# A change to a kernel

A Trainium2 kernel in Tile for eight cores. Each change is traced through the code before it is run; then its result is given, and at the end why.

## The inputs

From the reference program:

~~~python
kernel_name = 'mk_early_fusion_d1_tok_img1024_r4_20f143'
~~~

The reference program's inputs, by name, type and shape, before any split over the cores:

~~~text
x: bfloat16 [16, 256, 64, 2]
txt: bfloat16 [16, 128, 256]
L0_tok_log_dt: bfloat16 [256]
L0_tok_inv_A_real: bfloat16 [256, 64]
L0_tok_A_imag: bfloat16 [256, 64]
L0_tok_B_ri: bfloat16 [256, 64, 2]
L0_attn_rby: bfloat16 [3]
L0_attn_Wq: bfloat16 [256, 256]
L0_attn_bq: bfloat16 [256]
L0_attn_Wk: bfloat16 [256, 256]
L0_attn_bk: bfloat16 [256]
L0_attn_Wv: bfloat16 [256, 256]
L0_attn_bv: bfloat16 [256]
L0_attn_Wo: bfloat16 [256, 256]
L0_attn_bo: bfloat16 [256]
L0_attn_ln_gamma: bfloat16 [256]
L0_attn_ln_beta: bfloat16 [256]
L0_ffn_shared_up: bfloat16 [2, 128, 256]
L0_ffn_shared_down: bfloat16 [2, 256, 128]
L0_ffn_routed_up: bfloat16 [16, 128, 256]
L0_ffn_routed_down: bfloat16 [16, 256, 128]
L0_ffn_router_w: bfloat16 [16, 256]
~~~

## The kernel

This version passes the check below. Parts that the changes do not touch are left out, as marked.

~~~python
import math
import numpy as np
import concourse.bass as bass
import concourse.tile as tile
from concourse import mybir
from concourse.masks import make_identity
F32 = mybir.dt.float32
BF = mybir.dt.bfloat16
ACT = mybir.ActivationFunctionType
ALU = mybir.AluOpType
AX = mybir.AxisListType
ALL = ("core_a", "core_b", "hbm")
GROUPS = [list(range(8))]
S = 384
# ... lines 15 to 23 left out
def _pos_table():
# ... lines 25 to 31 left out
    t = pos[:, :, None] / den[None, None, :] / (2 * math.pi)
    return np.repeat(t, 2, axis=2).astype(np.float32)
MROW = np.zeros((128, 4), np.float32)
AMASK = np.where(np.arange(128) % 32 >= 16, 0x7FFF, 0xFFFF).astype(np.uint16).reshape(128, 1)
# ... lines 36 to 38 left out
def kernel(tc, ins, outs):
    nc = tc.nc
    out = outs[0]
    with (
        tc.sbuf_pool(name="const", bufs=1) as cp,
        tc.psum_pool(name="ps", bufs=2) as pp,
    ):
        with tc.sbuf_pool(name="early", bufs=1) as ep:
            st = _early(tc, nc, ins, cp, ep, pp)
        with tc.sbuf_pool(name="work", bufs=2, reuse_waits="tile") as wp:
            _late(tc, nc, out, cp, wp, pp, st)
def _early(tc, nc, ins, cp, ep, pp):
    V, A, G, T = nc.vector, nc.scalar, nc.gpsimd, nc.tensor
    def ps2(dtype=F32):
        if dtype == F32:
            return pp.tile([128, 2, 512], F32, tag="s", name="pss")
        return pp.tile([128, 2, 1024], BF, tag="s", name="psz")
    def psc():
        return pp.tile([128, 512], F32, tag="c", name="psc")
    def ps(dtype=F32):
        if dtype == F32:
            return pp.tile([128, 512], F32, tag="a", name="psa")
        return pp.tile([128, 1024], BF, tag="a", name="psb")
    idb = cp.tile([128, 128], BF, name="idb")
    make_identity(nc, idb[:])
    prm = ep.tile([16, 2, 128], BF, name="prm")
    nc.sync.dma_start(out=prm[:, 0, :], in_=ins["L0_tok_inv_A_real"][:, :].rearrange("(g h) n -> g (h n)", h=2))
    ldt = ep.tile([16, 2], BF, name="ldt")
    nc.sync.dma_start(out=ldt[:], in_=ins["L0_tok_log_dt"][:].rearrange("(g h) -> g h", h=2))
    nc.sync.dma_start(out=prm[:, 1, :], in_=ins["L0_tok_A_imag"][:, :].rearrange("(g h) n -> g (h n)", h=2))
    bri = ep.tile([16, 128, 2], BF, name="bri")
    nc.sync.dma_start(out=bri[:], in_=ins["L0_tok_B_ri"][:, :, :].rearrange("(g h) n r -> g (h n) r", h=2))
    ctn = ep.tile([128, 4, 128], BF, name="ctn")
    nc.sync.dma_start(out=ctn[:], in_=ins["x"][:, :, :, :].rearrange("c (m f) n r -> (c m) f (n r)", f=4))
    wrm = cp.tile([1, 2], F32, name="wrm")
    V.memset(wrm[:], 0.0)
    A.activation(wrm[:], wrm[:], ACT.Exp)
    wn = {}
    for nm in ("Wq", "Wk", "Wv", "Wo"):
        w = ep.tile([128, 2, 256], BF, name="n" + nm)
        nc.sync.dma_start(out=w[:], in_=ins["L0_attn_" + nm][:, :].rearrange("(o p) i -> p o i", p=128))
        wn[nm] = w
    bqn = ep.tile([8, 32], BF, name="bqn")
    nc.sync.dma_start(out=bqn[:], in_=ins["L0_attn_bq"][:].rearrange("(o d) -> o d", o=8))
    ams = cp.tile([128, 1], mybir.dt.uint16, name="ams")
    amsd = nc.inline_tensor(AMASK, name="amsd")
    nc.sync.dma_start(out=ams[:], in_=amsd[:, :])
    msk = cp.tile([128, 4], F32, name="msk")
    mskd = nc.inline_tensor(MROW, name="mskd")
    nc.sync.dma_start(out=msk[:], in_=mskd[:, :])
    rby = cp.tile([128, 3], BF, name="rby")
    nc.sync.dma_start(out=rby[:], in_=ins["L0_attn_rby"][:].partition_broadcast(128))
    t0 = ep.tile([128, 3, 256], F32, name="t0")
    post = nc.inline_tensor(_pos_table(), name="postab")
    nc.sync.dma_start(out=t0[:], in_=post[:, :, :])
    txt = cp.tile([128, 2, 256], BF, name="txt")
    nc.sync.dma_start(out=txt[:], in_=ins["txt"][:, :, :].rearrange("b p d -> p b d"))
    bc = {}
    for nm in ("bv", "bo", "ln_gamma", "ln_beta"):
        w = cp.tile([128, 256], BF, name="c" + nm)
        nc.sync.dma_start(out=w[:], in_=ins["L0_attn_" + nm][:].partition_broadcast(128))
        bc[nm] = w
    rwn = ep.tile([16, 256], BF, name="rwn")
    nc.sync.dma_start(out=rwn[:], in_=ins["L0_ffn_router_w"][:, :])
    upn = cp.tile([128, 18, 256], BF, name="upn")
    dnn = cp.tile([128, 18, 2, 128], BF, name="dnn")
    nc.sync.dma_start(out=upn[:, 0:2, :], in_=ins["L0_ffn_shared_up"][:, :, :].rearrange("r e h -> e r h"))
    nc.sync.dma_start(out=dnn[:, 0:2, :, :], in_=ins["L0_ffn_shared_down"][:, :, :].rearrange("r (u p) e -> p r u e", p=128))
    ruv = ins["L0_ffn_routed_up"][:, :, :].rearrange("r e h -> e r h")
    rdv = ins["L0_ffn_routed_down"][:, :, :].rearrange("r (u p) e -> p r u e", p=128)
    for q in range(4):
        nc.sync.dma_start(out=upn[:, 2 + 4 * q : 6 + 4 * q, :], in_=ruv[:, 4 * q : 4 * q + 4, :])
        nc.sync.dma_start(out=dnn[:, 2 + 4 * q : 6 + 4 * q, :, :], in_=rdv[:, 4 * q : 4 * q + 4, :, :])
    ldb = ep.tile([16, 2, 64], BF, name="ldb")
    G.tensor_copy(ldb[:], ldt[:].unsqueeze(2).to_broadcast([16, 2, 64]))
    pkp = ps2(BF)
    pin = [prm[:, 0, :], ldb[:].rearrange("g h n -> g (h n)"), prm[:, 1, :], bri[:, :, 0], bri[:, :, 1]]
    for i, ap in enumerate(pin):
        T.transpose(pkp[:, 0, 16 * i : 16 * i + 16], ap, idb[0:16, 0:16])
    pv = pkp[:, 0, 0:80].rearrange("p (a g) -> p a g", g=16)
    ex = ep.tile([128, 2, 16], F32, name="ex")
    A.activation(ex[:], pv[:, 0:2, :], ACT.Exp)
    B2 = ep.tile([128, 2, 16], F32, name="B2")
    A.mul(B2[:], pv[:, 3:5, :], 2.0)
    P = ep.tile([128, 2, 17, 16], F32, name="P")
    U = ep.tile([128, 2, 16], F32, name="U")
    sq = ep.tile([128, 2, 16], F32, name="sq")
    V.scalar_tensor_tensor(U[:, 0, :], ex[:, 0, :], -0.5, ex[:, 1, :], ALU.mult, ALU.mult)
    V.scalar_tensor_tensor(U[:, 1, :], pv[:, 2, :], 0.5, ex[:, 1, :], ALU.mult, ALU.mult)
    V.tensor_mul(sq[:], U[:], U[:])
    V.tensor_add(sq[:, 0, :], sq[:, 0, :], sq[:, 1, :])
    V.scalar_tensor_tensor(sq[:, 1, :], U[:, 0, :], -2.0, sq[:, 0, :], ALU.mult, ALU.add)
    V.tensor_scalar(sq[:, 1, :], sq[:, 1, :], 1.0, None, ALU.add)
    V.tensor_scalar(sq[:, 0, :], sq[:, 0, :], -1.0, 1.0, ALU.mult, ALU.add)
    V.reciprocal(sq[:, 1, :], sq[:, 1, :])
    V.tensor_mul(P[:, 0, 1, :], sq[:, 0, :], sq[:, 1, :])
    V.scalar_tensor_tensor(P[:, 1, 1, :], U[:, 1, :], 2.0, sq[:, 1, :], ALU.mult, ALU.mult)
    ctp = ps2(BF)
    cv = ctp[:].rearrange("p a f -> p (a f)")[:, 0:512].rearrange("p (r u f) -> p r u f", r=2, u=2)
    for r in range(2):
        for u in range(2):
            for h in range(2):
                T.transpose(cv[64 * h : 64 * h + 64, r, u, :], ctn[:, u * 2 + h, r::2], idb[:])
    ct = ep.tile([128, 16, 2, 16], BF, name="ct")
    for r in range(2):
        A.mul(
            ct[:, :, r, :].rearrange("p (m u) c -> p u m c", u=2),
            cv[:, r].rearrange("p u (c m) -> p u m c", c=16),
            1.0 - 2.0 * r,
        )
    Yb = ep.tile([128, 16, 2, 2, 4, 16], BF, name="Yb")
    G1 = ep.tile([128, 4, 16], F32, name="G1")
    G2 = ep.tile([128, 4, 2, 16], F32, name="G2")
    def products(eng, a, t):
        if t == 0:
            in1 = G1[:, a, :].unsqueeze(2).unsqueeze(3).to_broadcast([128, 16, 2, 16])
        else:
            in1 = G2[:, a].rearrange("p r g -> p g r").unsqueeze(3).to_broadcast([128, 16, 2, 16])
        return eng.tensor_mul(Yb[:, :, t, :, a, :], ct[:], in1)
    G.tensor_copy(G1[:, 0, :], B2[:, 0, :])
    G.tensor_copy(G2[:, 0, 1, :], B2[:, 1, :])
    G.tensor_scalar(G2[:, 0, 0, :], B2[:, 1, :], -1.0, None, ALU.mult)
    products(G, 0, 0)
    products(G, 0, 1)
    Pb = ep.tile([128, 2, 64, 16], BF, name="Pb")
    V.memset(Pb[:, 0, 0:1, :], 1.0)
# ... lines 165 to 171 stand in the diff
        zi = P[:, 1:2, n : n + 1, :].to_broadcast([128, 2, n, 16])
        V.tensor_mul(m1[:, :, 0:n, :], src, zr)
        V.tensor_mul(m2[:, :, 0:n, :], src, zi)
# ... lines 175 to 180 stand in the diff
    def zsq(o, z):
        q = zt[:, 0, 0]
        V.tensor_mul(q, z, z)
        V.scalar_tensor_tensor(o[:, 1, :], z[:, 0, :], 2.0, z[:, 1, :], ALU.mult, ALU.mult)
        V.tensor_sub(o[:, 0, :], q[:, 0, :], q[:, 1, :])
    def zmul(o, z, w, n):
        a, b_ = zt[:, 0, 0:n], zt[:, 1, 0:n]
        V.tensor_mul(a, z, w[:, 0:1, :].unsqueeze(1).to_broadcast([128, n, 2, 16]))
        V.tensor_mul(b_, z, w[:, 1:2, :].unsqueeze(1).to_broadcast([128, n, 2, 16]))
        V.tensor_sub(o[0], a[:, :, 0, :], b_[:, :, 1, :])
        V.tensor_add(o[1], a[:, :, 1, :], b_[:, :, 0, :])
    zsq(ZZ[:, 0], P[:, :, 16, :])
    zsq(ZZ[:, 1], ZZ[:, 0])
    zsq(ZZ[:, 2], ZZ[:, 1])
    zmul((ZZ[:, 3:4, 0, :], ZZ[:, 3:4, 1, :]), ZZ[:, 1:2], ZZ[:, 2], 1)
    zmul((G1[:, 1:4, :], G2[:, 1:4, 1, :]), ZZ[:, 1:4], B2[:], 3)
# ... lines 197 to 202 stand in the diff
    V.tensor_mul(b2[:], Pb[:, :, 1:32, :], z32[:, 1:2, :].unsqueeze(2).to_broadcast([128, 2, 31, 16]))
# ... lines 204 to 231 stand in the diff
        for c2 in range(2):
            for h in range(2):
                tot += cc.remote_dma_broadcast_einops(
                    hk[:, c2, h, :],
                    Ks[64 * h + c2 : 64 * h + 64 : 2].rearrange("p g b -> p (g b)"),
                    remote_sem=cc.sems[0],
                    rearrange="R (a S) (g b) -> S (R g) (a b)",
                    sizes={"a": 4, "g": 16, "b": 64},
# ... lines 240 to 263 stand in the diff
    gam = cp.tile([128, 256], F32, name="gam")
    G.tensor_scalar(gam[:], bc["ln_gamma"][:], scl[:, 3:4], None, ALU.mult)
    wT = {}
    for nm in ("Wk", "Wq"):
        w = cp.tile([128, 2, 16, 32], BF, name="t" + nm)
        if nm == "Wk":
            V.memset(w[:], 0.0)
        p = ps(BF)
        for o in range(2):
            for i in range(2):
                T.transpose(p[:, i * 256 + o * 128 : i * 256 + o * 128 + 128], wn[nm][:, o, i * 128 : i * 128 + 128], idb[:])
        for i in range(2):
            pv = p[:, i * 256 : i * 256 + 256].rearrange("p (h d) -> p h d", d=16)
            A.copy(w[:, i, :, 0:16], pv)
            if nm == "Wq":
                A.copy(w[:, i, :, 16:32], pv)
        wT[nm] = w
    for nm in ("Wv", "Wo"):
        w = cp.tile([128, 2, 256], BF, name="t" + nm)
        p = ps(BF)
        for o in range(2):
            for i in range(2):
                T.transpose(p[:, i * 256 + o * 128 : i * 256 + o * 128 + 128], wn[nm][:, o, i * 128 : i * 128 + 128], idb[:])
        A.copy(w[:].rearrange("p i o -> p (i o)"), p[:, 0:512])
        wT[nm] = w
    bq2 = ep.tile([8, 2, 2, 16], BF, name="bq2")
    G.tensor_copy(bq2[:], bqn[:].rearrange("o (h d) -> o h d", h=2).unsqueeze(2).to_broadcast([8, 2, 2, 16]))
    bcol = cp.tile([128, 4], F32, name="bcol")
    p = ps(BF)
    for u in range(2):
        T.transpose(p[64 * u : 64 * u + 64, 0:8], bq2[:].rearrange("o h r d -> o (h r d)"), idb[0:8, 0:8])
    for u in range(2):
        V.tensor_copy(bcol[64 * u : 64 * u + 64, :], p[64 * u : 64 * u + 64, u:8:2])
    onesb = cp.tile([128, 128], BF, name="onesb")
    V.memset(onesb[:], 1.0)
    hpw = cp.tile([128, 4], F32, name="hpw")
    G.memset(hpw[:, 0:3], -0.5)
    G.memset(hpw[:, 3:4], 0.5)
    wsq = ep.tile([128, 512], F32, name="wsq")
    wac = ep.tile([128, 1], F32, name="wac")
    wab = ep.tile([128, 1], BF, name="wab")
    cc1 = cp.tile([128, 1], F32, name="cc1")
    A.activation(wsq[:], wn["Wk"][:].rearrange("p o i -> p (o i)"), ACT.Square, accum_out=wac[:])
    V.tensor_scalar(wab[:], wac[:], 1.0 / 256.0, None, ALU.mult)
    p = ps()
    T.matmul(p[:, 0:1], lhsT=onesb[:], rhs=wab[:], start=True, stop=True)
    V.tensor_copy(cc1[:], p[:, 0:1])
    G.tensor_tensor(cc1[:], cc1[:], hpw[:, 3:4], ALU.pow)
    G.tensor_tensor(cc1[:], cc1[:], msk[:, 1:2], ALU.mult)
    rw = cp.tile([128, 2, 16], BF, name="rw")
    p = ps(BF)
    for i in range(2):
        T.transpose(p[:, 16 * i : 16 * i + 16], rwn[:, 128 * i : 128 * i + 128], idb[0:16, 0:16])
    V.tensor_copy(rw[:].rearrange("p i e -> p (i e)"), p[:, 0:32])
    sel = cp.tile([128, 16, 128], BF, name="sel")
    G.tensor_copy(sel[:], idb[:, 0:16].unsqueeze(2).to_broadcast([128, 16, 128]))
    return dict(
        txt=txt, hk=hk, pe=pe, pebo=pebo, bc=bc, scl=scl, gam=gam, wT=wT, bcol=bcol, cc1=cc1, rw=rw, upn=upn, dnn=dnn,
        idb=idb, onesb=onesb, hpw=hpw, msk=msk, ams=ams, sel=sel, ps=ps, ps2=ps2, psc=psc,
    )
def _late(tc, nc, out, cp, wp, pp, st_):
    V, A, G, T = nc.vector, nc.scalar, nc.gpsimd, nc.tensor
    txt, hk, pe, pebo, bc, scl, gam, wT, bcol, cc1, rw, upn, dnn, idb, onesb, hpw, msk, ams, sel, ps, ps2, psc = (
# ... lines 327 to 376 stand in the diff
                T.matmul(
                    kbp[:, g : g + 1],
                    lhsT=wT["Wk"][:, i, 4 * g : 4 * g + 4, :].rearrange("p h d -> p (h d)"),
                    rhs=xmb[:, i : i + 1],
                    start=(g == 0 and i == 0),
                    stop=(i == 1),
                    skip_group_check=True,
# ... lines 384 to 406 stand in the diff
                T.matmul(
# ... lines 408 to 414 stand in the diff
                ALU.mult,
# ... lines 416 to 423 stand in the diff
                sp = ps2()
                for d in range(2):
                    h = hp * 2 + d
# ... lines 427 to 434 stand in the diff
                V.reduce_max(mx[:, t, 2 * hp : 2 * hp + 2], sp[:, :, 0:S], axis=AX.X)
        ng = wp.tile([128, 3, 16], BF, name="ng", bufs=1)
        V.tensor_copy(ng[:], mx[:])
        np_ = ps(BF)
        for t in range(3):
            T.transpose(np_[0:16, t * 128 : t * 128 + 128], ng[:, t, :], idb[:])
# ... lines 441 to 650 stand in the diff
~~~

## The check

Each version is built for the chip and then run in the instruction-level simulator with its race detector on. The run must end, and the outputs must be finite and agree with the reference within bounds. A version can fail by a data race, a semaphore race, a deadlock, NaN or inf, wrong values, a read of memory that it has not written, or a refusal by the build. The simulator fills memory that was never written with NaN and refuses most reads of bytes that still belong to an earlier tile. Tile gives a tile its slot at its first write; tiles of one tag take their slots in the order in which the code first writes them, while other ready work may be reordered; a deadlock over slots is found when the kernel is built.

## Change 1, to the kernel above

~~~diff
--- before.py
+++ after.py
@@ -165,7 +165,7 @@
     V.memset(Pb[:, 1, 0:1, :], 0.0)
     m1 = ep.tile([128, 2, 16, 16], F32, name="m1")
     m2 = ep.tile([128, 2, 16, 16], F32, name="m2")
-    for k in range(5):
+    def level(k):
         n = 1 << k
         src = P[:, :, 1 : n + 1, :]
         zr = P[:, 0:1, n : n + 1, :].to_broadcast([128, 2, n, 16])
@@ -175,6 +175,8 @@
         dst = (P if n < 16 else Pb)[:, :, n + 1 : 2 * n + 1, :]
         V.tensor_sub(dst[:, 0], m1[:, 0, 0:n, :], m2[:, 1, 0:n, :])
         V.tensor_add(dst[:, 1], m1[:, 1, 0:n, :], m2[:, 0, 0:n, :])
+    for k in range(4):
+        level(k)
     A.copy(Pb[:, :, 1:17, :], P[:, :, 1:17, :])
     ZZ = ep.tile([128, 4, 2, 16], F32, name="ZZ")
     zt = ep.tile([128, 2, 3, 2, 16], F32, name="zt")
@@ -197,6 +199,7 @@
     V.tensor_scalar(G2[:, 1:4, 0, :], G2[:, 1:4, 1, :], -1.0, None, ALU.mult)
     z32 = ep.tile([128, 2, 16], BF, name="z32")
     V.tensor_copy(z32[:], ZZ[:, 0])
+    level(4)
     b1 = ep.tile([128, 2, 31, 16], BF, name="b1")
     b2 = ep.tile([128, 2, 31, 16], BF, name="b2")
     V.tensor_mul(b1[:], Pb[:, :, 1:32, :], z32[:, 0:1, :].unsqueeze(2).to_broadcast([128, 2, 31, 16]))
@@ -204,28 +207,33 @@
     V.tensor_sub(Pb[:, 0, 33:64], b1[:, 0], b2[:, 1])
     V.tensor_add(Pb[:, 1, 33:64], b1[:, 1], b2[:, 0])
     products(G, 1, 0)
-    products(V, 1, 1)
     products(V, 2, 0)
-    products(G, 2, 1)
     products(V, 3, 0)
+    products(G, 1, 1)
+    products(V, 2, 1)
     last = products(V, 3, 1)
     Ks = ep.tile([128, 16, 64], BF, name="Ks")
     kps = [ps2(), ps2()]
-    kvs = [k[:].rearrange("p a (g b) -> p (a g) b", b=64) for k in kps]
-    for u in range(2):
-        for g in range(8 * u, 8 * u + 8):
-            for q, (t, r, w) in enumerate(((0, 0, 0), (1, 1, 0), (0, 1, 1), (1, 0, 1))):
-                for h in range(2):
-                    r0 = 64 * h
-                    T.matmul(
-                        kvs[h][r0 : r0 + 64, g, :],
-                        lhsT=Yb[r0 : r0 + 64, g, t, r].rearrange("p a c -> p (a c)"),
-                        rhs=Pb[r0 : r0 + 64, w, :, g],
-                        start=(q == 0),
-                        stop=(q == 3),
-                    )
-        A.copy(Ks[0:64, 8 * u : 8 * u + 8], kvs[0][0:64, 8 * u : 8 * u + 8])
-        V.tensor_copy(Ks[64:128, 8 * u : 8 * u + 8], kvs[1][64:128, 8 * u : 8 * u + 8])
+    for t in range(2):
+        for u in range(2):
+            kv = kps[u][:].rearrange("p a (g b) -> p a g b", b=64)
+            for g in range(8):
+                for q, (t_, r, w) in enumerate(((0, 0, 0), (0, 1, 1), (1, 1, 0), (1, 0, 1))):
+                    if t_ != t:
+                        continue
+                    for h in range(2):
+                        r0 = 64 * h
+                        T.matmul(
+                            kv[r0 : r0 + 64, h, g, :],
+                            lhsT=Yb[r0 : r0 + 64, 8 * u + g, t, r].rearrange("p a c -> p (a c)"),
+                            rhs=Pb[r0 : r0 + 64, w, :, 8 * u + g],
+                            start=(q == 0 and g == 0),
+                            stop=(q == 3),
+                            skip_group_check=True,
+                        )
+            if t == 1:
+                A.copy(Ks[0:64, 8 * u : 8 * u + 8], kv[0:64, 0])
+                V.tensor_copy(Ks[64:128, 8 * u : 8 * u + 8], kv[64:128, 1])
     hk = cp.tile([128, 2, 2, 256], BF, name="hk")
     with tc.collective(replica_groups=GROUPS, shared_outs=[hk[:]], sems=1) as cc:
         tot = 0
@@ -240,24 +248,26 @@
                 ) or 16
         cc.wait_inc(cc.sems[0], tot, acquire=[hk[:]])
     scl = cp.tile([128, 8], F32, name="scl")
-    with tc.issue_after(last.ins):
-        V.tensor_scalar(scl[:, 0:1], rby[:, 2:3], 0.1 * math.sin(2.0 * math.pi * 0.25), 1.0, ALU.mult, ALU.add)
-        V.reciprocal(scl[:, 0:1], scl[:, 0:1])
-        V.tensor_scalar(scl[:, 1:2], rby[:, 0:1], 0.1, 1.0, ALU.mult, ALU.add)
-        V.scalar_tensor_tensor(scl[:, 2:3], rby[:, 1:2], 0.05, scl[:, 1:2], ALU.mult, ALU.add)
-        V.scalar_tensor_tensor(scl[:, 2:3], rby[:, 2:3], 0.15, scl[:, 2:3], ALU.mult, ALU.add)
-        V.tensor_scalar(scl[:, 2:3], scl[:, 2:3], 0.25, None, ALU.mult)
-        V.scalar_tensor_tensor(scl[:, 3:4], rby[:, 2:3], 0.05, scl[:, 1:2], ALU.mult, ALU.add)
-        V.tensor_scalar(scl[:, 4:5], rby[:, 1:2], 1e-6, 1e-5, ALU.mult, ALU.add)
-        V.tensor_scalar(scl[:, 5:6], rby[:, 2:3], 0.1 * math.sin(2.0 * math.pi * 0.5), 1.0, ALU.mult, ALU.add)
-        V.memset(scl[:, 6:7], 1e-5)
-        pe = cp.tile([128, 3, 256], F32, name="pe")
-        pebo = cp.tile([128, 3, 256], F32, name="pebo")
-        V.tensor_scalar(t0[:], t0[:], scl[:, 0:1], None, ALU.mult)
-        V.tensor_scalar(t0[:, :, 1::2], t0[:, :, 1::2], 0.25, None, ALU.add)
-        BIG = 12582912.0
-        V.tensor_scalar(pe[:], t0[:], BIG, BIG, ALU.add, ALU.subtract)
-        V.tensor_sub(t0[:], t0[:], pe[:])
+    G.tensor_scalar(scl[:, 0:1], rby[:, 2:3], 0.1 * math.sin(2.0 * math.pi * 0.25), 1.0, ALU.mult, ALU.add)
+    V.reciprocal(scl[:, 0:1], scl[:, 0:1])
+    G.tensor_scalar(scl[:, 1:2], rby[:, 0:1], 0.1, 1.0, ALU.mult, ALU.add)
+    G.tensor_scalar(scl[:, 7:8], rby[:, 1:2], 0.05, None, ALU.mult)
+    G.tensor_add(scl[:, 2:3], scl[:, 7:8], scl[:, 1:2])
+    G.tensor_scalar(scl[:, 7:8], rby[:, 2:3], 0.15, None, ALU.mult)
+    G.tensor_add(scl[:, 2:3], scl[:, 7:8], scl[:, 2:3])
+    G.tensor_scalar(scl[:, 2:3], scl[:, 2:3], 0.25, None, ALU.mult)
+    G.tensor_scalar(scl[:, 7:8], rby[:, 2:3], 0.05, None, ALU.mult)
+    G.tensor_add(scl[:, 3:4], scl[:, 7:8], scl[:, 1:2])
+    G.tensor_scalar(scl[:, 4:5], rby[:, 1:2], 1e-6, 1e-5, ALU.mult, ALU.add)
+    G.tensor_scalar(scl[:, 5:6], rby[:, 2:3], 0.1 * math.sin(2.0 * math.pi * 0.5), 1.0, ALU.mult, ALU.add)
+    G.memset(scl[:, 6:7], 1e-5)
+    pe = cp.tile([128, 3, 256], F32, name="pe")
+    pebo = cp.tile([128, 3, 256], F32, name="pebo")
+    G.tensor_scalar(t0[:], t0[:], scl[:, 0:1], None, ALU.mult)
+    G.tensor_scalar(t0[:, :, 1::2], t0[:, :, 1::2], 0.25, None, ALU.add)
+    BIG = 12582912.0
+    G.tensor_scalar(pe[:], t0[:], BIG, BIG, ALU.add, ALU.subtract)
+    G.tensor_sub(t0[:], t0[:], pe[:])
     A.activation(pe[:], t0[:], ACT.Sin, scale=6.283185)
     A.activation(wrm[:], wrm[:], ACT.Exp)
     G.tensor_add(pebo[:], pe[:], bc["bo"][:].unsqueeze(1).to_broadcast([128, 3, 256]))
@@ -327,50 +337,67 @@
         st_[k]
         for k in "txt hk pe pebo bc scl gam wT bcol cc1 rw upn dnn idb onesb hpw msk ams sel ps ps2 psc".split()
     )
-    QT = cp.tile([128, 4, 2 * S], BF, name="QT")
-    KT = cp.tile([128, 4, 2 * S], BF, name="KT")
-    Vp = cp.tile([128, 2, 3, 16, 17], BF, name="Vp")
-    V.memset(Vp[:, :, :, :, 16:17], 1.0)
-    xr = cp.tile([128, 2, 3, 256], F32, name="xr")
-    hb = cp.tile([128, 2, 3, 256], F32, name="hb")
-    h2 = cp.tile([128, 2, 3, 256], F32, name="h2")
+    QT = [cp.tile([128, 4, S], BF, name="QT%d" % b) for b in range(2)]
+    KT = [cp.tile([128, 4, S], BF, name="KT%d" % b) for b in range(2)]
+    Vp = [cp.tile([128, 3, 16, 17], BF, name="Vp%d" % b) for b in range(2)]
+    xr = [cp.tile([128, 3, 256], F32, name="xr%d" % b) for b in range(2)]
+    hb = [cp.tile([128, 3, 256], F32, name="hb%d" % b) for b in range(2)]
+    h2 = [cp.tile([128, 3, 256], F32, name="h2%d" % b) for b in range(2)]
+    xb1 = [cp.tile([128, 3, 256], BF, name="xb1%d" % b) for b in range(2)]
+    xT2 = [cp.tile([128, 2, S], BF, name="xT2%d" % b) for b in range(2)]
+    osb = [cp.tile([128, 3, 256], BF, name="osb%d" % b) for b in range(2)]
+    gB = [cp.tile([128, 16, S], BF, name="gB%d" % b) for b in range(2)]
+    gd = [nc.dram_tensor("gd%d" % b, [16, S], BF) for b in range(2)]
+    sums = cp.tile([128, 2, 3, 16], F32, name="sums")
     upT = cp.tile([128, 18, 2, 128], BF, name="upT")
     dnT = cp.tile([128, 18, 256], BF, name="dnT")
-    xb1 = cp.tile([128, 2, 3, 256], BF, name="xb1")
-    xT2 = cp.tile([128, 2, 2, S], BF, name="xT2")
-    gT = cp.tile([128, 2, S], BF, name="gT")
-    gp = cp.tile([128, 2, 3, 128], BF, name="gp")
-    V.memset(gp[:], 0.0)
-    osb = cp.tile([128, 2, 3, 256], BF, name="osb")
-    sums = cp.tile([128, 2, 2, 3, 8], F32, name="sums")
+    for b in range(2):
+        V.memset(Vp[b][:, :, :, 16:17], 1.0)
     def stats(src, eps, nm):
         st = wp.tile([128, 6], F32, name="st" + nm, bufs=4)
         mv = wp.tile([128, 2], F32, name="mv" + nm, bufs=4)
         rs = wp.tile([128, 1], F32, name="rs" + nm, bufs=4)
         V.bn_stats(st[:], src)
         V.bn_aggr(mv[:], st[:])
-        V.tensor_scalar(rs[:], mv[:, 1:2], eps, None, ALU.add)
-        G.tensor_tensor(rs[:], rs[:], hpw[:, 0:1], ALU.pow)
-        return mv, rs
+        pw = G.tensor_scalar(rs[:], mv[:, 1:2], eps, -0.5, ALU.add, ALU.pow)
+        return mv, rs, pw
+    xss = {}
     def ln1(b, t):
         src = txt[:, b, :] if t == 2 else hk[:, b, t, :]
-        mv, rs = stats(src, 1e-5, "a")
-        xs = wp.tile([128, 256], F32, name="xs", bufs=4)
+        mv, rs, pw = stats(src, 1e-5, "a")
+        xs = wp.tile([128, 256], F32, name="xs", bufs=6)
         V.tensor_scalar(xs[:], src, mv[:, 0:1], rs[:], ALU.subtract, ALU.mult)
-        V.tensor_add(xb1[:, b, t, :], xs[:], pe[:, t, :])
-        G.tensor_add(xr[:, b, t, :], xs[:], pebo[:, t, :])
-        G.tensor_add(hb[:, b, t, :], src, bc["ln_beta"][:])
+        V.tensor_add(xb1[b][:, t, :], xs[:], pe[:, t, :])
+        xss[b, t] = (xs, src)
+        return pw
+    def ln1_rest(b, t):
+        xs, src = xss[b, t]
+        G.tensor_add(xr[b][:, t, :], xs[:], pebo[:, t, :])
+        G.tensor_add(hb[b][:, t, :], src, bc["ln_beta"][:])
     def qkv(b):
-        cs = slice(b * S, b * S + S)
         xT = wp.tile([128, 2, S], BF, name="xT")
-        xm = wp.tile([128, 2], F32, name="xm")
         xmb = wp.tile([128, 2], BF, name="xmb")
+        xp = [ps(BF), ps(BF)]
+        for t in (2, 0, 1):
+            for i in range(2):
+                T.transpose(xp[i][:, t * 128 : t * 128 + 128], xb1[b][:, t, i * 128 : i * 128 + 128], idb[:])
+        if b == 0:
+            A.copy(xT[:, 0, :], xp[0][:, 0:S])
+        else:
+            V.tensor_copy(xT[:, 0, :], xp[0][:, 0:S])
+        V.tensor_copy(xT[:, 1, :], xp[1][:, 0:S])
+        xmp = ps()
         for i in range(2):
-            xp = ps(BF)
-            for t in (2, 0, 1):
-                T.transpose(xp[:, t * 128 : t * 128 + 128], xb1[:, b, t, i * 128 : i * 128 + 128], idb[:])
-            A.activation(xT[:, i, :], xp[:, 0:S], ACT.Copy, accum_out=xm[:, i : i + 1])
-        V.tensor_scalar(xmb[:], xm[:], -1.0 / S, None, ALU.mult)
+            for k, t in enumerate((2, 0, 1)):
+                T.matmul(
+                    xmp[:, i : i + 1],
+                    lhsT=xb1[b][:, t, i * 128 : i * 128 + 128],
+                    rhs=onesb[:, 0:1],
+                    start=(i == 0 and k == 0),
+                    stop=(k == 2),
+                    skip_group_check=True,
+                )
+        V.tensor_scalar(xmb[:], xmp[:, 0:2], -1.0 / S, None, ALU.mult)
         kbp = ps()
         for g in range(4):
             for i in range(2):
@@ -384,23 +411,30 @@
                 )
         kb = wp.tile([128, 4], F32, name="kb")
         V.tensor_scalar(kb[:], kbp[:, 0:4], cc1[:], None, ALU.add)
+        def proj(nm, g, p):
+            for i in range(2):
+                T.matmul(
+                    p,
+                    lhsT=wT[nm][:, i, 4 * g : 4 * g + 4, :].rearrange("p h d -> p (h d)"),
+                    rhs=xT[:, i, :],
+                    start=(i == 0),
+                    stop=(i == 1),
+                )
         for g in range(4):
-            for nm in ("Wk", "Wq"):
-                p = ps()
-                for i in range(2):
-                    T.matmul(
-                        p[:, 0:S],
-                        lhsT=wT[nm][:, i, 4 * g : 4 * g + 4, :].rearrange("p h d -> p (h d)"),
-                        rhs=xT[:, i, :],
-                        start=(i == 0),
-                        stop=(i == 1),
-                    )
-                if nm == "Wk":
-                    V.tensor_scalar(KT[:, g, cs], p[:, 0:S], kb[:, g : g + 1], scl[:, 2:3], ALU.add, ALU.mult)
-                else:
-                    A.activation(QT[:, g, cs], p[:, 0:S], ACT.Identity, bias=bcol[:, g : g + 1])
-                    qu = QT[:, g, cs].bitcast(mybir.dt.uint16)
-                    V.tensor_scalar(qu, qu, ams[:], None, ALU.bitwise_and)
+            if b == 0:
+                pq = ps2()
+                pk_, pq_ = pq[:, 0, 0:S], pq[:, 1, 0:S]
+            else:
+                pk_, pq_ = ps()[:, 0:S], ps()[:, 0:S]
+            proj("Wq", g, pq_)
+            proj("Wk", g, pk_)
+            if b == 0:
+                A.activation(QT[b][:, g, :], pq_, ACT.Identity, bias=bcol[:, g : g + 1])
+            else:
+                V.tensor_scalar(QT[b][:, g, :], pq_, bcol[:, g : g + 1], None, ALU.add)
+            qu = QT[b][:, g, :].bitcast(mybir.dt.uint16)
+            V.tensor_scalar(qu, qu, ams[:], None, ALU.bitwise_and)
+            V.tensor_scalar(KT[b][:, g, :], pk_, kb[:, g : g + 1], scl[:, 2:3], ALU.add, ALU.mult)
         for t in range(3):
             p = ps()
             for i in range(2):
@@ -408,7 +442,7 @@
                     p[:, 0:256], lhsT=xT[:, i, t * 128 : t * 128 + 128], rhs=wT["Wv"][:, i, :], start=(i == 0), stop=(i == 1)
                 )
             V.scalar_tensor_tensor(
-                Vp[:, b, t, :, 0:16],
+                Vp[b][:, t, :, 0:16],
                 p[:, 0:256].rearrange("p (h d) -> p h d", d=16),
                 scl[:, 5:6],
                 bc["bv"][:].rearrange("p (h d) -> p h d", d=16),
@@ -416,8 +450,7 @@
                 ALU.add,
             )
     def true_max(b):
-        cs = slice(b * S, b * S + S)
-        V.tensor_scalar(KT[:, :, cs], KT[:, :, cs], msk[:, 2:3], msk[:, 3:4], ALU.mult, ALU.add)
+        V.tensor_scalar(KT[b][:], KT[b][:], msk[:, 2:3], msk[:, 3:4], ALU.mult, ALU.add)
         mx = wp.tile([128, 3, 16], F32, name="mx", bufs=1)
         for t in range(3):
             for hp in range(8):
@@ -427,8 +460,8 @@
                     g, j = h // 4, h % 4
                     T.matmul(
                         sp[:, d, 0:S],
-                        lhsT=QT[32 * j : 32 * j + 16, g, b * S + t * 128 : b * S + t * 128 + 128],
-                        rhs=KT[32 * j : 32 * j + 16, g, cs],
+                        lhsT=QT[b][32 * j : 32 * j + 16, g, t * 128 : t * 128 + 128],
+                        rhs=KT[b][32 * j : 32 * j + 16, g, :],
                         start=True,
                         stop=True,
                     )
@@ -441,210 +474,239 @@
         ngT = wp.tile([16, S], BF, name="ngT", bufs=1)
         V.tensor_copy(ngT[:], np_[0:16, 0:S])
         for g in range(4):
-            nc.sync.dma_start(out=QT[16:128:32, g, cs], in_=ngT[4 * g : 4 * g + 4, :])
-    def attn(b, exact=False):
-        cs = slice(b * S, b * S + S)
+            nc.sync.dma_start(out=QT[b][16:128:32, g, :], in_=ngT[4 * g : 4 * g + 4, :])
+    def attn(b, exact=False, hooks=()):
         nr = 17 if exact else 32
         if exact:
             true_max(b)
-        OT = wp.tile([128, 2, S], BF, name="OT")
         acc = {}
-        def logits(g, t):
-            E = wp.tile([128, 4, S], BF, name="E", bufs=4)
-            for jp in range(2):
-                sp = ps2()
-                for d in range(2):
-                    j = jp * 2 + d
-                    T.matmul(
-                        sp[:, d, 0:S],
-                        lhsT=KT[32 * j : 32 * j + nr, g, b * S + t * 128 : b * S + t * 128 + 128],
-                        rhs=QT[32 * j : 32 * j + nr, g, cs],
-                        start=True,
-                        stop=True,
-                    )
-                A.activation(E[:, 2 * jp : 2 * jp + 2, :], sp[:, :, 0:S], ACT.Exp)
+        def logits(q, t, hp):
+            E = wp.tile([128, 2, 4, 128], BF, name="E", bufs=6)
+            sp = ps2()
+            for k in range(8):
+                g, j = 2 * hp + k // 4, k % 4
+                d, c = j % 2, 2 * (k // 4) + j // 2
+                T.matmul(
+                    sp[:, d, c * 128 : c * 128 + 128],
+                    lhsT=KT[b][32 * j : 32 * j + nr, g, t * 128 : t * 128 + 128],
+                    rhs=QT[b][32 * j : 32 * j + nr, g, q * 128 : q * 128 + 128],
+                    start=True,
+                    stop=True,
+                    skip_group_check=True,
+                )
+            A.activation(E[:].rearrange("p d c k -> p d (c k)"), sp[:], ACT.Exp)
             return E
-        def values(g, t, E):
-            u = g // 2
-            if g % 2 == 0 and t == 0:
-                acc[u] = psc()
-            av = acc[u][:, 0:408].rearrange("p (q h d) -> p q h d", q=3, h=8)
-            for j in range(4):
-                h = 4 * g + j
-                for q in range(3):
-                    T.matmul(
-                        av[:, q, h % 8, :],
-                        lhsT=E[:, j, q * 128 : q * 128 + 128],
-                        rhs=Vp[:, b, t, h, :],
-                        start=(g % 2 == 0 and t == 0 and j == 0 and q == 0),
-                        stop=(t == 2),
-                        skip_group_check=True,
-                    )
-            if g % 2 == 1 and t == 2:
-                V.tensor_copy(sums[:, b, u], av[:, :, :, 16])
-                rc = wp.tile([128, 3, 8], F32, name="rc")
-                V.reciprocal(rc[:], sums[:, b, u])
-                O = wp.tile([128, 3, 8, 16], BF, name="O")
-                V.tensor_mul(O[:], av[:, :, :, 0:16], rc[:].unsqueeze(3).to_broadcast([128, 3, 8, 16]))
+        def values(q, t, hp, E):
+            if t == 0 and hp == 0:
+                acc[q] = psc()
+            av = acc[q][:, 0:272].rearrange("p (h d) -> p h d", d=17)
+            for k in range(8):
+                j = k % 4
+                d, c = j % 2, 2 * (k // 4) + j // 2
+                h = 8 * hp + k
+                T.matmul(
+                    av[:, h, :],
+                    lhsT=E[:, d, c, :],
+                    rhs=Vp[b][:, t, h, :],
+                    start=(t == 0 and hp == 0 and k == 0),
+                    stop=(t == 2),
+                    skip_group_check=True,
+                )
+            if t == 2 and hp == 1:
+                V.tensor_copy(sums[:, b, q, :], av[:, :, 16])
+                rc = wp.tile([128, 16], F32, name="rc")
+                V.reciprocal(rc[:], sums[:, b, q, :])
+                O = wp.tile([128, 16, 16], BF, name="O")
+                V.tensor_mul(O[:], av[:, :, 0:16], rc[:].unsqueeze(2).to_broadcast([128, 16, 16]))
                 op = ps(BF)
-                for q in range(3):
-                    T.transpose(op[:, q * 128 : q * 128 + 128], O[:, q].rearrange("p h d -> p (h d)"), idb[:])
-                V.tensor_copy(OT[:, u, :], op[:, 0:S])
+                for u in range(2):
+                    T.transpose(op[:, u * 128 : u * 128 + 128], O[:, 8 * u : 8 * u + 8, :].rearrange("p h d -> p (h d)"), idb[:])
+                OT = wp.tile([128, 2, 128], BF, name="OT")
+                V.tensor_copy(OT[:].rearrange("p u q -> p (u q)"), op[:, 0:256])
+                post(b, q, OT)
         prev = None
-        for g in range(4):
+        for q in range(3):
             for t in range(3):
-                E = logits(g, t)
-                if prev is not None:
-                    values(*prev)
-                prev = (g, t, E)
+                for hp in range(2):
+                    E = logits(q, t, hp)
+                    if prev is not None:
+                        values(*prev)
+                        if prev[1] == 2 and prev[2] == 1 and len(hooks) > prev[0]:
+                            hooks[prev[0]]()
+                    prev = (q, t, hp, E)
         values(*prev)
-        return OT
-    def flag(b):
-        ok = wp.tile([128, 48], F32, name="ok")
-        cnt = wp.tile([128, 1], F32, name="cnt")
-        cntb = wp.tile([128, 1], BF, name="cntb")
-        fl = wp.tile([1, 1], mybir.dt.int32, name="fl")
-        sm = sums[:, b].rearrange("p u q h -> p (u q h)")
-        V.tensor_scalar(ok[:], sm, 1e-25, None, ALU.is_ge)
-        V.scalar_tensor_tensor(ok[:], sm, 1e32, ok[:], ALU.is_le, ALU.mult)
-        V.reduce_sum(cnt[:], ok[:], axis=AX.X)
-        V.tensor_copy(cntb[:], cnt[:])
+        if len(hooks) > 2:
+            hooks[2]()
+    def post(b, t, OT):
         p = ps()
-        T.matmul(p[0:1, 0:1], lhsT=onesb[:, 0:1], rhs=cntb[:], start=True, stop=True)
-        V.tensor_scalar(fl[:], p[0:1, 0:1], 128.0 * 48.0 - 0.5, None, ALU.is_lt)
-        return fl
-    def post(b, OT):
-        rp = psr = None
-        lg = wp.tile([128, 3, 20], F32, name="lg")
-        V.memset(lg[:, :, 16:20], -3e38)
-        xc = wp.tile([128, 3, 256], BF, name="xc")
-        for t in range(3):
-            p = ps()
-            y = wp.tile([128, 256], F32, name="y", bufs=3)
-            for i in range(2):
-                T.matmul(
-                    p[:, 0:256], lhsT=OT[:, i, t * 128 : t * 128 + 128], rhs=wT["Wo"][:, i, :], start=(i == 0), stop=(i == 1)
-                )
-            V.tensor_add(y[:], p[:, 0:256], xr[:, b, t, :])
-            mv, rs = stats(y[:], scl[:, 4:5], "b")
-            V.scalar_tensor_tensor(y[:], y[:], mv[:, 0:1], gam[:], ALU.subtract, ALU.mult)
-            V.scalar_tensor_tensor(h2[:, b, t, :], y[:], rs[:], hb[:, b, t, :], ALU.mult, ALU.add)
-            mv, rs = stats(h2[:, b, t, :], 1e-5, "c")
-            V.tensor_scalar(xc[:, t, :], h2[:, b, t, :], mv[:, 0:1], rs[:], ALU.subtract, ALU.mult)
+        y = wp.tile([128, 256], F32, name="y", bufs=3)
         for i in range(2):
-            xp = ps(BF)
-            for t in range(3):
-                T.transpose(xp[:, t * 128 : t * 128 + 128], xc[:, t, i * 128 : i * 128 + 128], idb[:])
-            V.tensor_copy(xT2[:, b, i, :], xp[:, 0:S])
+            T.matmul(p[:, 0:256], lhsT=OT[:, i, :], rhs=wT["Wo"][:, i, :], start=(i == 0), stop=(i == 1))
+        V.tensor_add(y[:], p[:, 0:256], xr[b][:, t, :])
+        mv, rs, _ = stats(y[:], scl[:, 4:5], "b")
+        V.scalar_tensor_tensor(y[:], y[:], mv[:, 0:1], gam[:], ALU.subtract, ALU.mult)
+        V.scalar_tensor_tensor(h2[b][:, t, :], y[:], rs[:], hb[b][:, t, :], ALU.mult, ALU.add)
+        mv, rs, _ = stats(h2[b][:, t, :], 1e-5, "c")
+        xc = wp.tile([128, 256], BF, name="xc")
+        V.tensor_scalar(xc[:], h2[b][:, t, :], mv[:, 0:1], rs[:], ALU.subtract, ALU.mult)
+        xp = ps(BF)
+        for i in range(2):
+            T.transpose(xp[:, i * 128 : i * 128 + 128], xc[:, i * 128 : i * 128 + 128], idb[:])
+        V.tensor_copy(xT2[b][:, :, t * 128 : t * 128 + 128], xp[:, 0:256].rearrange("p (i q) -> p i q", i=2))
+    def router(b, t0, t1):
+        n = t1 - t0
+        c0, c1 = t0 * 128, t1 * 128
         rp = ps()
-        for t in range(3):
+        for t in range(n):
             for i in range(2):
                 T.matmul(
                     rp[:, 16 * t : 16 * t + 16],
-                    lhsT=xT2[:, b, i, t * 128 : t * 128 + 128],
+                    lhsT=xT2[b][:, i, c0 + t * 128 : c0 + t * 128 + 128],
                     rhs=rw[:, i, :],
                     start=(t == 0 and i == 0),
                     stop=(i == 1),
                     skip_group_check=True,
                 )
-        V.tensor_copy(lg[:, :, 0:16], rp[:, 0:48].rearrange("p (t e) -> p t e", e=16))
+        lg = wp.tile([128, 3, 20], F32, name="lg")
+        V.memset(lg[:, :, 16:20], -3e38)
+        V.tensor_copy(lg[:, 0:n, 0:16], rp[:, 0 : 16 * n].rearrange("p (t e) -> p t e", e=16))
         m8 = wp.tile([128, 3, 8], F32, name="m8")
         rep = wp.tile([128, 3, 20], F32, name="rep")
         ex = wp.tile([128, 3, 16], F32, name="ex")
         dn = wp.tile([128, 3, 16], F32, name="dn")
         rm = wp.tile([128, 3], F32, name="rm")
-        for t in range(3):
+        gp = wp.tile([128, 3, 16], BF, name="gp")
+        for t in range(n):
             V.max(m8[:, t, :], lg[:, t, 0:16])
-        V.tensor_sub(ex[:], lg[:, :, 0:16], m8[:, :, 0:1].to_broadcast([128, 3, 16]))
-        A.activation(ex[:], ex[:], ACT.Tanh, scale=0.5)
-        V.memset(m8[:, :, 4:8], -3e38)
-        for t in range(3):
+        exn, dnn_ = ex[:, 0:n, :], dn[:, 0:n, :]
+        V.tensor_sub(exn, lg[:, 0:n, 0:16], m8[:, 0:n, 0:1].to_broadcast([128, n, 16]))
+        A.activation(exn, exn, ACT.Tanh, scale=0.5)
+        V.memset(m8[:, 0:n, 4:8], -3e38)
+        for t in range(n):
             V.match_replace(rep[:, t, :], m8[:, t, :], lg[:, t, :], 3e38)
-        V.tensor_tensor(rep[:, :, 0:16], rep[:, :, 0:16], lg[:, :, 0:16], ALU.not_equal)
-        V.tensor_scalar(dn[:], ex[:], -1.0, 1.0, ALU.mult, ALU.add)
-        V.reciprocal(dn[:], dn[:])
-        V.scalar_tensor_tensor(ex[:], ex[:], 1.0, dn[:], ALU.add, ALU.mult)
-        V.reduce_sum(rm[:], ex[:], axis=AX.X)
-        V.tensor_mul(ex[:], ex[:], rep[:, :, 0:16])
-        V.reciprocal(rm[:], rm[:])
-        V.tensor_mul(gp[:, b, :, 0:16], ex[:], rm[:].unsqueeze(2).to_broadcast([128, 3, 16]))
+        V.tensor_tensor(rep[:, 0:n, 0:16], rep[:, 0:n, 0:16], lg[:, 0:n, 0:16], ALU.not_equal)
+        V.tensor_scalar(dnn_, exn, -1.0, 1.0, ALU.mult, ALU.add)
+        V.reciprocal(dnn_, dnn_)
+        V.scalar_tensor_tensor(exn, exn, 1.0, dnn_, ALU.add, ALU.mult)
+        V.reduce_sum(rm[:, 0:n], exn, axis=AX.X)
+        V.tensor_mul(exn, exn, rep[:, 0:n, 0:16])
+        V.reciprocal(rm[:, 0:n], rm[:, 0:n])
+        V.tensor_mul(gp[:, 0:n, :], exn, rm[:, 0:n].unsqueeze(2).to_broadcast([128, n, 16]))
         gtp = ps(BF)
-        for t in range(3):
-            T.transpose(gtp[:, t * 128 : t * 128 + 128], gp[:, b, t, :], idb[:])
-        V.tensor_copy(gT[:, b, :], gtp[:, 0:S])
-    def moe(b):
-        fo = [psc(), psc()]
-        for ep in range(9):
+        for t in range(n):
+            T.transpose(gtp[0:16, t * 128 : t * 128 + 128], gp[:, t, :], idb[:])
+        gT = wp.tile([16, S], BF, name="gT")
+        V.tensor_copy(gT[:, c0:c1], gtp[0:16, 0 : n * 128])
+        nc.sync.dma_start(out=gd[b][:, c0:c1], in_=gT[:, c0:c1])
+        nc.sync.dma_start(out=gB[b][:, :, c0:c1], in_=gd[b][:, c0:c1].partition_broadcast(128))
+    def moe(b, t0, t1):
+        n = (t1 - t0) * 128
+        c0, c1 = t0 * 128, t1 * 128
+        per = {384: 2, 256: 4, 128: 8}[n]
+        fo = [psc() for _ in range((t1 - t0 + 1) // 2)]
+        for e in range(0, 18, per):
+            k = min(per, 18 - e)
             u = ps2()
-            for d in range(2):
-                for i in range(2):
-                    T.matmul(
-                        u[:, d, 0:S], lhsT=upT[:, 2 * ep + d, i, :], rhs=xT2[:, b, i, :], start=(i == 0), stop=(i == 1)
-                    )
-            ac = wp.tile([128, 2, S], BF, name="ac", bufs=4)
-            A.activation(ac[:], u[:, :, 0:S], ACT.Gelu)
-            if ep > 0:
+            for i in range(k):
+                if per == 2:
+                    o = u[:, i, 0:S]
+                else:
+                    o = u[:].rearrange("p a f -> p (a f)")[:, i * n : i * n + n]
                 for d in range(2):
-                    gb = ps()
-                    T.matmul(gb[:, 0:S], lhsT=sel[:, 2 * ep + d - 2, :], rhs=gT[:, b, :], start=True, stop=True)
-                    V.tensor_mul(ac[:, d, :], ac[:, d, :], gb[:, 0:S])
-            for d in range(2):
-                for t in range(3):
+                    T.matmul(o, lhsT=upT[:, e + i, d, :], rhs=xT2[b][:, d, c0:c1], start=(d == 0), stop=(d == 1), skip_group_check=True)
+            ac = wp.tile([128, 1024], BF, name="ac", bufs=4)
+            av = ac[:, 0 : k * n].rearrange("p (k c) -> p k c", c=n)
+            if per == 2:
+                A.activation(av, u[:, :, 0:S], ACT.Gelu)
+            else:
+                A.activation(ac[:, 0 : k * n], u[:].rearrange("p a f -> p (a f)")[:, 0 : k * n], ACT.Gelu)
+            i0 = max(0, 2 - e)
+            if i0 < k:
+                V.tensor_mul(av[:, i0:k], av[:, i0:k], gB[b][:, e + i0 - 2 : e + k - 2, c0:c1])
+            for i in range(k):
+                for t in range(t1 - t0):
                     T.matmul(
                         fo[t // 2][:, (t % 2) * 256 : (t % 2) * 256 + 256],
-                        lhsT=ac[:, d, t * 128 : t * 128 + 128],
-                        rhs=dnT[:, 2 * ep + d, :],
-                        start=(ep == 0 and d == 0 and t != 1),
-                        stop=(ep == 8 and d == 1),
+                        lhsT=av[:, i, t * 128 : t * 128 + 128],
+                        rhs=dnT[:, e + i, :],
+                        start=(e == 0 and i == 0 and t % 2 == 0),
+                        stop=(e + i == 17),
                         skip_group_check=True,
                     )
-        for t in range(3):
-            V.tensor_add(osb[:, b, t, :], fo[t // 2][:, (t % 2) * 256 : (t % 2) * 256 + 256], h2[:, b, t, :])
+        for t in range(t1 - t0):
+            V.tensor_add(osb[b][:, t0 + t, :], fo[t // 2][:, (t % 2) * 256 : (t % 2) * 256 + 256], h2[b][:, t0 + t, :])
     def expert_weights():
-        for e0 in range(0, 18, 4):
-            ne = min(4, 18 - e0)
+        k = 0
+        for e0 in range(0, 18, 2):
             for src, dst in ((upn, upT), (dnn, dnT)):
                 p = ps(BF)
-                for e in range(ne):
+                for e in range(2):
                     for i in range(2):
                         sv = src[:, e0 + e, i * 128 : i * 128 + 128] if src is upn else src[:, e0 + e, i, :]
                         T.transpose(p[:, (e * 2 + i) * 128 : (e * 2 + i + 1) * 128], sv, idb[:])
-                dv = dst[:, e0 : e0 + ne].rearrange("p e i f -> p (e i f)") if src is upn else dst[:, e0 : e0 + ne].rearrange("p e f -> p (e f)")
-                V.tensor_copy(dv, p[:, 0 : ne * 256])
+                dv = dst[:, e0 : e0 + 2]
+                dv = dv.rearrange("p e i f -> p (e i f)") if src is upn else dv.rearrange("p e f -> p (e f)")
+                A.copy(dv, p[:, 0:512])
     def send(b):
         ev = wp.tile([128, 8, 768], BF, name="ev")
         with tc.collective(replica_groups=GROUPS, shared_outs=[ev[:]], sems=1) as cc:
             cc.remote_dma_broadcast_einops(
-                ev[:], osb[:, b].rearrange("p t f -> p (t f)"), remote_sem=cc.sems[0], repeat="R p f -> S p R f"
+                ev[:], osb[b][:].rearrange("p t f -> p (t f)"), remote_sem=cc.sems[0], repeat="R p f -> S p R f"
             )
             cc.wait_inc(cc.sems[0], 16, acquire=[ev[:]])
-        ov = out[:, :, :].rearrange("(R c) s d -> R c s d", c=2)
-        for R in range(8):
-            nc.sync.dma_start(out=ov[R, b, 0:256, :].rearrange("(p t) d -> p (t d)", t=2), in_=ev[:, R, 0:512])
-            nc.sync.dma_start(out=ov[R, b, 256:384, :], in_=ev[:, R, 512:768])
-    def guard(b, fl):
-        rv = nc.values_load(fl[0:1, 0:1], min_val=0, max_val=1)
-        with tc.If(rv > 0):
-            post(b, attn(b, exact=True))
-            moe(b)
-    for b in range(2):
-        ln1(b, 2)
-    for t in range(2):
-        ln1(0, t)
+        ov = out[:, :, :].rearrange("(R c) s d -> c s R d", c=2)
+        for t in range(2):
+            nc.sync.dma_start(out=ov[b, t:256:2], in_=ev[:, :, t * 256 : t * 256 + 256])
+        nc.sync.dma_start(out=ov[b, 256:384], in_=ev[:, :, 512:768])
+    def flags():
+        ok = wp.tile([128, 96], F32, name="ok")
+        cnt = wp.tile([128, 1], F32, name="cnt")
+        cntb = wp.tile([128, 2], BF, name="cntb")
+        call = cp.tile([128, 8, 2], BF, name="call")
+        fl = cp.tile([1, 1], mybir.dt.int32, name="fl")
+        fs = cp.tile([1, 1], F32, name="fs")
+        sm = sums[:].rearrange("p b q h -> p (b q h)")
+        V.memset(cntb[:], 0.0)
+        V.tensor_scalar(ok[:], sm, 1e-25, None, ALU.is_ge)
+        V.scalar_tensor_tensor(ok[:], sm, 1e32, ok[:], ALU.is_le, ALU.mult)
+        V.reduce_sum(cnt[:], ok[:], axis=AX.X)
+        V.tensor_copy(cntb[:, 0:1], cnt[:])
+        with tc.collective(replica_groups=GROUPS, shared_outs=[call[:]], sems=1) as cc:
+            cc.remote_dma_broadcast_einops(call[:], cntb[:], remote_sem=cc.sems[0], repeat="R p f -> S p R f")
+            cc.wait_inc(cc.sems[0], 16, acquire=[call[:]])
+        p = ps()
+        T.matmul(p[0:1, 0:16], lhsT=onesb[:, 0:1], rhs=call[:].rearrange("p r f -> p (r f)"), start=True, stop=True)
+        V.reduce_sum(fs[:], p[0:1, 0:16], axis=AX.X)
+        V.tensor_scalar(fl[:], fs[:], 8.0 * 128.0 * 96.0 - 0.5, None, ALU.is_lt)
+        return fl
+    pws = [ln1(b, 2) for b in range(2)]
+    with tc.issue_after(pws[1].ins):
+        for b in range(2):
+            ln1_rest(b, 2)
+    expert_weights()
+    pws = [ln1(0, t) for t in range(2)]
+    with tc.issue_after(pws[1].ins):
+        for t in range(2):
+            ln1_rest(0, t)
     qkv(0)
-    for t in range(2):
-        ln1(1, t)
-    O0 = attn(0)
-    qkv(1)
-    expert_weights()
-    f0 = flag(0)
-    post(0, O0)
-    O1 = attn(1)
-    f1 = flag(1)
-    post(1, O1)
-    moe(0)
-    guard(0, f0)
+    def mid():
+        pws = [ln1(1, t) for t in range(2)]
+        with tc.issue_after(pws[1].ins):
+            for t in range(2):
+                ln1_rest(1, t)
+        qkv(1)
+    attn(0, hooks=(mid, lambda: None, lambda: router(0, 0, 3)))
+    attn(1, hooks=(lambda: None, lambda: router(1, 0, 2), lambda: router(1, 2, 3)))
+    fl = flags()
+    moe(0, 0, 3)
     send(0)
-    moe(1)
-    guard(1, f1)
+    moe(1, 0, 2)
+    moe(1, 2, 3)
     send(1)
+    rv = nc.values_load(fl[0:1, 0:1], min_val=0, max_val=1)
+    with tc.If(rv > 0):
+        for b in range(2):
+            attn(b, exact=True)
+            router(b, 0, 3)
+            moe(b, 0, 3)
+            send(b)
~~~

### Trace

1. The diff in order:
   - `level(k)` replaces the loop; levels 0-3 run at once and `level(4)` after `z32`. It touches P, Pb, m1, m2.
   - `products` are reordered. The K matmuls become t-outer over `kps[u]` (tag "s"), with bank h per half.
   - The `scl` and `t0` work, all but the reciprocal, moves to GpSimd, without `issue_after`.
   - `_late` tiles are split per b; `gB` and `gd` are new; `sums` is reshaped; `gT` and `gp` shrink.
   - `stats` uses one `G.tensor_scalar` with pow; `ln1` is split and `xs` has 6 bufs.
   - `qkv` has two transpose tiles, `xmp`, and `pq` in tag "s" for b=0.
   - `attn` goes by query tile, with a new `sp` layout and hooks. `post`, `router`, `moe`, `send`, `flags` and the final `If` are rewritten.

2. Does `b1` read unwritten Pb? Level 3 has n=8 and writes P 9..16. `A.copy` fills Pb 1..16. Level 4 has n=16, reads P 1..16 and writes Pb 17..32 before `b1` reads `Pb[:, :, 1:32, :]`. The following adds write 33..63, and index 0 has its memsets. Every index is covered.

3. K accumulation. `kps[0]` and `kps[1]` fill both slots of tag "s", two banks each. At t=0, g=0, q=0, `start` clears bank h in the quadrants of half h. The q=1 matmul adds; g=1, q=0 has no start and finds clear bits, so it overwrites. At t=1, q=2 and q=3 add, down to g=7. The other u is in other banks. Half h=0 (rows 0-63) writes bank 0 and h=1 (rows 64-127) bank 1, so these two row tiles never share a bank. The copies take `kv[0:64, 0]` and `kv[64:128, 1]`, which are those bytes.

4. The `scl` chain: col 7 is written before each read, and col 2 becomes 0.05·rby1 + col 1, then + 0.15·rby2, then ×0.25, as before. All operands are SBUF, legal for GpSimd, and the pool tiles carry their dependencies.

5. Space. Const bytes are roughly: old weights and tables 41.5K, QT and KT 12.3K, Vp 3.3K, xr/hb/h2 18.4K, xb1/xT2/osb 9.2K, gB 24.6K, upT/dnT 18.4K, about 128K in all. Work: E 12.3K, ac 8.2K, ev 24.6K, xs 6.1K and about 15K of others, about 67K. The sum, about 195,000 bytes, is well below about 208 KiB.

6. Can `xs` or PSUM slots deadlock? `ln1` is called six times (two, two, two) and `xs` has six bufs, so none waits. `xp[0]` and `xp[1]` take both "a" slots and are copied out before `xmp` is written. In `mid`, an `sp` may be live, but `qkv(1)` uses only tag "a". `acc[q]` takes one "c" slot per q and is evacuated at t=2, hp=1. `moe(0)` takes two "c" slots, `moe(1,0,2)` one, `moe(1,2,3)` one. No cycle appears.

7. `xmp`: column 0 starts at i=0, k=0; column 1 finds clear bits, overwrites, then adds. It sums all 384 tokens, and −1/S gives the same mean as before.

8. The logits layout. The output is `sp[:, d, c * 128 : c * 128 + 128]` with `d, c = j % 2, 2 * (k // 4) + j // 2`, and the operands start at partition `32 * j` with `nr` = 32. By hand for q=0, t=0, hp=0:
   - k=0: j=0, rows 0-31, bank 0, columns 0-127.
   - k=1: j=1, rows 32-63, bank 1, columns 0-127.
   - k=2: j=2, rows 64-95, bank 0, columns 128-255.
   - k=3: j=3, rows 96-127, bank 1, columns 128-255.
   - k=4: j=0 again, bank 0, columns 256-383.
   - k=7: j=3, bank 1, columns 384-511.

   Values are whole: each start clears bits only, and nothing accumulates later.

9. Does anything keep k=0 and k=2 apart in bank 0? Both write all 128 partitions, so all four quadrants of one bank, from row tiles 0 and 64. The Trainium skill (TensorE: Matmul & The Clock Gate) states that matmuls in distinct row groups run concurrently, starting about 4 ns apart; N=128 streams for 53 ns or more. k=2 is thus in flight beside k=0, and k=1 between them does not separate them. The Trainium skill (PSUM — Partial Sum Buffer) says different row tiles may not access the same bank at once, that software must synchronize them, and that at four or more fp32 columns it measured the collision error. Disjoint columns do not help.

10. Does the dependency tracking close it? Two TensorE instructions in one tile receive queue order only, and no wait lies between k=0 and k=2. The removed code used `sp[:, d, 0:S]` with j = 2·jp + d, so each bank of a tile had exactly one row tile. The untouched layout of `true_max` does the same. The new packing drops that separation: the suspicion stands, in every call from q=0 to q=2, both batches.

11. `values`: E is indexed with the same d, c, so head h gets its own exponentials. 16·17=272 columns fit a bank, and one start per q is right. K is 128 there, so there is a single row tile.

12. `moe` for n=256: per=4; at e=0, i0=2 and gB 0..1 meet experts 2..3; the last e=16 has k=2 and gB 14..15. For n=128, 8 blocks fill 1024 columns, and each block's two matmuls finish before the next start. All use 128 rows.

13. `send` writes rows t, t+2, ... from `ev[:, :, t*256:...]`, equal to row 2p+t as before.

14. `flags`: counts are at most 96, exact in bf16; eight cores give 98304 against 98303.5, and the spare column is zero. All cores reach the same decision, so the sends inside the `If` are taken by all or none. The lowering of a collective inside `If` is not decided by printed lines.

15. Weighing: arithmetic, bits, slots and space close. The finding is step 9: row tiles 0 and 64, and 32 and 96, write one bank with nothing ordering them. It occurs on every schedule from the first logits call. The forecast is a PSUM bank conflict. The doubt is whether the simulator's checker counts alternating row tiles as overlapping.

Verdict before the run: it fails with a data race (chance of passing: 36 in 100).

### Result

The version was refused by the build.

~~~text
AssertionError: tensor_scalar on nc.gpsimd: op0=add and op1=pow must each be one of bypass, add, subtract, mult, max, min, is_equal, is_gt, is_ge, is_le, is_lt, the Pool engine's TENSOR_SCALAR op set (neuron-cc: NCC_IXCG966 "Instruction engine check failed (Pool)"; a bit-vector op pair is a Vector-engine-only form there, NCC_IBIR766). not_equal and the bit-vector ops run on nc.vector.tensor_scalar; divide, pow, mod and abs_max on neither engine's tensor_scalar
~~~

## Trying a fix

The message refuses a `tensor_scalar` on `nc.gpsimd` whose op0 is `add` and op1 is `pow`; `add` is in the Pool op set and `pow` is not. The change brings that pair about in `stats`, by `pw = G.tensor_scalar(rs[:], mv[:, 1:2], eps, -0.5, ALU.add, ALU.pow)`, which fuses the former VectorE add and GpSimd `tensor_tensor` pow. VectorE's `tensor_scalar` is no way out, since the message excludes `pow` there too. A repair has to add `eps`, which is a number or `scl[:, 4:5]`, and then raise to -0.5 through `tensor_tensor` with `hpw[:, 0:1]`, as the passing version did. The pow instruction must stay on GpSimd and be returned as `pw`, because `issue_after` queues `ln1_rest` behind it. The other printed GpSimd `tensor_scalar` calls use only mult, add and subtract.

~~~diff
--- before.py
+++ after.py
@@ -360,5 +360,6 @@
         V.bn_stats(st[:], src)
         V.bn_aggr(mv[:], st[:])
-        pw = G.tensor_scalar(rs[:], mv[:, 1:2], eps, -0.5, ALU.add, ALU.pow)
+        V.tensor_scalar(rs[:], mv[:, 1:2], eps, None, ALU.add)
+        pw = G.tensor_tensor(rs[:], rs[:], hpw[:, 0:1], ALU.pow)
         return mv, rs, pw
     xss = {}
~~~

Both patched instructions stood in the passing version, with the same operands, so this refusal is closed and `rs` keeps its value. No tile or byte is added, and `hpw` is written in `_early`. The build stopped early, so later faults may have been hidden: the row tiles of `logits` sharing a bank, which step 9 suspects, and the collectives inside the final `If`. These leave the outcome only a little better than even. Chance of passing: 56 in 100.

The patched version failed with a data race.

~~~text
concourse.bass_interp.WorkerRaceCondition: Worker process crashed during simulation: 1 (exit code 1), 2 (exit code 1), 3 (exit code 1), 4 (exit code 1), 5 (exit code 1), 6 (exit code 1), 7 (exit code 1), 8 (exit code 1)
Worker 1 raised bass_rust.PsumBankConflict: PSUM bank conflict (core 0): PE WRITE(pss_761) and the earlier PE WRITE(pss_761) both use PSUM bank 0, partitions 0-31, and nothing orders them: the earlier instruction is PE instruction #554 and engine PE is only synchronized with PE instructions through #540. PSUM collision: two Tensor Engine matmuls from different row tiles (stationary operands at SBUF partitions 0 and 64, tiling mode 32x128) write the same PSUM bank quadrant (partitions 0-127 and 0-127) without ordering. The PE array runs different row tiles of one tiling mode concurrently; on tr [cut]
[cut]
~~~

### A second try, on top of the first

The first try's cause was right: the refusal is gone, and the fault that step 9 named, hidden until then, now shows. The message, cut after its explanation begins, puts `pss_761`, bank 0, partitions 0-31 under two PE writes, from row tiles 0 and 64 (tiling mode 32x128). PE #554 is the earlier write; PE is synchronized only through #540. In `logits`, `d = j % 2` sends k=0 (j=0) and k=2 (j=2) to bank 0, and j=1 and j=3 to bank 1. Disjoint columns do not help. One j per bank is needed: a pair of heads j per tile, with the four g as column blocks. So j becomes `2 * hp + d` and g becomes `c`; `values` must index heads by `4 * c + 2 * hp + d`. Elsewhere, `true_max` and the K matmuls already keep one row tile per bank.

~~~diff
--- before.py
+++ after.py
@@ -486,6 +486,6 @@
             sp = ps2()
             for k in range(8):
-                g, j = 2 * hp + k // 4, k % 4
-                d, c = j % 2, 2 * (k // 4) + j // 2
+                d, c = k % 2, k // 2
+                g, j = c, 2 * hp + d
                 T.matmul(
                     sp[:, d, c * 128 : c * 128 + 128],
@@ -503,7 +503,6 @@
             av = acc[q][:, 0:272].rearrange("p (h d) -> p h d", d=17)
             for k in range(8):
-                j = k % 4
-                d, c = j % 2, 2 * (k // 4) + j // 2
-                h = 8 * hp + k
+                d, c = k % 2, k // 2
+                h = 4 * c + 2 * hp + d
                 T.matmul(
                     av[:, h, :],
~~~

Each bank of an `sp` tile now receives four 128-column blocks from one row tile, which queue order covers. A later tile in the slot waits for the `Exp` read. Over hp=0 and hp=1 the formula `4 * c + 2 * hp + d` gives every head 0-15 once, and the single start in `values` remains first. Sizes and slots are unchanged. What is untested lies behind the first logits: the routing, `flags`, and the sends inside `If`. Chance of passing: 68 in 100.

The patched version passed the check.

The pass bears out both causes. The patch cures both faults; it gives up the fused `tensor_scalar` and the four row tiles in one `sp` tile. That the pow instruction must "be returned as `pw`" is too strong: that keeps `ln1_rest` queued behind it, which the values do not need. "A repair has to" raise through `tensor_tensor` is too strong as well: a reciprocal and a square root would form the same power. "One j per bank is needed" holds only without an ordering wait. The pass does not show that the arm of `tc.If(rv > 0)` was entered, and the patched version was not run on a chip.

## Why change 1 failed

Two rules decide the case. For the refusal, the build's own message requires that each op of a Pool `tensor_scalar` lie in the Pool set. Before the change, the power ran as a `tensor_tensor` with its exponent in `hpw`, outside that rule.

For the second fault, two matmuls from different row tiles of one tiling mode may not write one PSUM bank and quadrant unordered. The Trainium skill (PSUM — Partial Sum Buffer) leaves that ordering to software, and between these two writes of one tile Tile adds none beyond queue order. The removed loop was safe because each bank of a tile held one head.

On a chip. The build refuses this version, so no program exists and nothing reaches a chip.

The trace in hindsight. No step tested the line that the build refused. Step 1 listed "`stats` uses one `G.tensor_scalar` with pow" and nothing returned to it. Step 4 checked legality only for the `scl` chain, and chiefly by memory space. Its ops do lie in the set, but that reason does not show it.

The printed code hinted at the limit. The kernel before the change kept add and pow apart, and `hpw` holds -0.5 and 0.5 as tensors, so that pow can run as `G.tensor_tensor`, for `cc1` too. A power by immediate would need no such tensor.

Steps 8, 9 and 10 hold, and the second run confirmed their conflict once the build went through. The verdict named a data race, which was the second fault; the version as given was refused earlier, by the build. The doubt in step 15 is settled too: the checker does count alternating row tiles as overlapping.

To carry over. When a change fuses two ops into one `tensor_scalar` or moves it to `nc.gpsimd`, check both ops against that instruction's op set on that engine. A constant kept as a tensor only to feed `ALU.pow` through `tensor_tensor` is a reason to doubt the immediate form. When matmuls with small K of one tiling mode are packed into one PSUM bank and quadrant, keep them in a single row tile or put a wait or an explicit drain between the row tiles; disjoint columns are not enough.
